# A change to a kernel

A Trainium2 kernel in Tile. Each change is traced through the code before it is run; then its result is given, and at the end why.

## The inputs

From the reference program:

~~~python
kernel_name = 'mk_conv_preact_d2_conv_nchw64_e1c7c7'
def setup_inputs(seed: int = 0):
    np.random.seed(seed)
    _w = jnp.asarray
    def _rec_inputs():
        import jax
        import jax.numpy as jnp
        _gk = jax.random.key(seed)
        x = -0.0006537 + 1.001 * jax.random.normal(jax.random.fold_in(_gk, 1), (4, 64, 96, 96), jnp.float32)
        return x
    x = _rec_inputs()
    def _L0_conv_setup():
        import jax, jax.numpy as jnp
        import numpy as np
        key = jax.random.key(seed)
        ks = jax.random.split(key, 10)
        B, C, H, W = (4, 64, 96, 96)
        C8 = C // 8
        R = C // 16
        s = 0.05
        return {'x': jax.random.normal(ks[0], (B, C, H, W), dtype=jnp.float32), 'wq': jax.random.normal(ks[1], (C8, C), dtype=jnp.float32) * s, 'bq': jnp.zeros((C8,), dtype=jnp.float32), 'wk': jax.random.normal(ks[2], (C8, C), dtype=jnp.float32) * s, 'bk': jnp.zeros((C8,), dtype=jnp.float32), 'wv': jax.random.normal(ks[3], (C, C), dtype=jnp.float32) * s, 'bv': jnp.zeros((C,), dtype=jnp.float32), 'ca_w1': jax.random.normal(ks[4], (R, C), dtype=jnp.float32) * s, 'ca_w2': jax.random.normal(ks[5], (C, R), dtype=jnp.float32) * s}
    _L0_conv_all = _L0_conv_setup()
    _L0_conv_in = {k: v for k, v in _L0_conv_all.items() if k in ('wq', 'bq', 'wk', 'bk', 'wv', 'bv', 'ca_w1', 'ca_w2', )}
    del _L0_conv_all
    def _L1_conv_setup():
        import jax, jax.numpy as jnp
        import numpy as np
        key = jax.random.key(seed)
        ks = jax.random.split(key, 5)
        B, C_in, C_out, H, W, k = (16, 64, 64, 256, 256, 16)
        scale = 1.0 / (C_in * C_out)
        return {'u': jax.random.normal(ks[0], (B, C_in, H, W), dtype=jnp.float32), 'W_pos_re': scale * jax.random.normal(ks[1], (C_in, C_out, k, k), dtype=jnp.float32), 'W_pos_im': scale * jax.random.normal(ks[2], (C_in, C_out, k, k), dtype=jnp.float32), 'W_neg_re': scale * jax.random.normal(ks[3], (C_in, C_out, k, k), dtype=jnp.float32), 'W_neg_im': scale * jax.random.normal(ks[4], (C_in, C_out, k, k), dtype=jnp.float32)}
    _L1_conv_all = _L1_conv_setup()
    _L1_conv_in = {k: v for k, v in _L1_conv_all.items() if k in ('W_pos_re', 'W_pos_im', 'W_neg_re', 'W_neg_im', )}
    del _L1_conv_all
    return {
        "x": x,
        "L0_conv_wq": _L0_conv_in["wq"],
        "L0_conv_bq": _L0_conv_in["bq"],
        "L0_conv_wk": _L0_conv_in["wk"],
        "L0_conv_bk": _L0_conv_in["bk"],
        "L0_conv_wv": _L0_conv_in["wv"],
        "L0_conv_bv": _L0_conv_in["bv"],
        "L0_conv_ca_w1": _L0_conv_in["ca_w1"],
        "L0_conv_ca_w2": _L0_conv_in["ca_w2"],
        "L1_conv_W_pos_re": _L1_conv_in["W_pos_re"],
        "L1_conv_W_pos_im": _L1_conv_in["W_pos_im"],
        "L1_conv_W_neg_re": _L1_conv_in["W_neg_re"],
        "L1_conv_W_neg_im": _L1_conv_in["W_neg_im"],
    }
~~~

## The kernel

This version passes the check below. Parts that the changes do not touch are left out, as marked.

~~~python
from contextlib import ExitStack
import concourse.bass as bass
import concourse.tile as tile
from concourse import mybir
from concourse._compat import with_exitstack
F32 = mybir.dt.float32
F32R = mybir.dt.float32r
AF = mybir.ActivationFunctionType
ALU = mybir.AluOpType
AX = mybir.AxisListType
PSUM = bass.MemoryType.PSUM
P = 128
B, C, H, W = 4, 64, 96, 96
N = H * W
HALF = N // 2
HIDDEN = B - 1
C8 = C // 8
R = C // 16
KW = 16
KH = 32
NB = 512
NBLK = HALF // NB
NKEY = 2 * NBLK
NCH = N // P
TILES = 2 * NCH
SIZE, HEAD = 7, 4
DIRECT = 12
AHEAD = 6 * SIZE
ALL = B * NBLK * TILES
ENGINES = {mybir.EngineType.PE, mybir.EngineType.Activation, mybir.EngineType.DVE}
LAG = 8
SIDE = 4
STRIP = 8 * W
SQ = 32
NSQ = H // SQ
NSTRIP = HALF // STRIP
ADDED = (4, 5)
APART, APART_LAST = 6, 4
GN_EPS = 1e-5
QK = 4 * C8
FIRST = {"wq": P, "wk": P, "wv": C + 2 * C8, "pav": P, "bq": 1, "bk": 1, "low": 2, "nhalf": 1,
         "bv": P, "bqk": 2 * C8}
SECOND = {"w1": R, "w2": P, "fw": 2 * KW, "fh": 4 * KH, "gh": 2 * H, "gw": 4 * W}
PLACE, _at = {}, 0
for _name, _n in {**FIRST, **SECOND}.items():
    PLACE[_name] = slice(_at, _at + _n)
    _at += _n
NCONST = _at
NFIRST = sum(FIRST.values())
NSLOT = 6
NEARLY = 12
NGROUP = 2
NPICK = 2
PICK = C + 4 * (NPICK - 1)
LATE = {"fw": NSQ * P, "fh": NGROUP * 2 * P, "pick": SIDE * PICK, "gh": 2 * P}
@with_exitstack
def tile_kernel(ctx: ExitStack, tc: tile.TileContext, x, cst, late, spec, out):
    nc = tc.nc
    xf = x.rearrange("b c (e h) w -> b e c (h w)", e=2)
    outf = out.rearrange("b c (e h) w -> b e c (h w)", e=2)
    def read(to, p, cols, queues):
        for e in range(2):
            queues[e].dma_start(to[bass.ts(e, C)], xf[p][e, :, cols])
    def write(p, cols, of, queues):
        for e in range(2):
            queues[e].dma_start(outf[p][e, :, cols], of[bass.ts(e, C)])
    const = ctx.enter_context(tc.tile_pool(name="const", bufs=1))
    xpool = ctx.enter_context(tc.tile_pool(name="xpool", bufs=1))
    small = ctx.enter_context(tc.tile_pool(name="small", bufs=2))
    dram = ctx.enter_context(tc.tile_pool(name="dram", bufs=1, space=bass.MemoryType.DRAM))
    cs = const.tile([P, NCONST], F32, tag="cs", name="cs")
    xs = []
    for p in range(B):
        xt = xpool.tile([P, HALF], F32, tag=f"x{p}", name=f"x{p}")
        step = NB if p == 0 else 3 * NB
        for s in range(HALF // step):
            cols = bass.ts(s, step)
            read(xt[:, cols], p, cols, (nc.sync, nc.scalar if p == 0 else nc.sync))
        if p == 0:
            nc.sync.dma_start(cs[:, :NFIRST], cst[:, :NFIRST])
        xs.append(xt)
    nc.sync.dma_start(cs[:, NFIRST:], cst[:, NFIRST:])
    vTs = [xpool.tile([P, NCH, C], F32, tag=f"vT{i}", name=f"vT{i}") for i in range(2)]
    def named(name, rows=P):
        return cs[:rows, PLACE[name]]
    pav, nhalf, low_sb = named("pav"), named("nhalf"), named("low")
    turn, moved = [0], [None, None]
    def evacuate(dst, src):
        turn[0] ^= 1
        if turn[0]:
            moved[0] = nc.vector.tensor_copy(dst, src)
        else:
            moved[1] = nc.scalar.copy(dst, src)
    def group_stats(stats, bank, name):
        mv = small.tile([P, 2], F32, tag=f"mv_{name}", name=f"mv_{name}", bufs=1)
        mr = small.tile([P, 2], F32, tag=f"mr_{name}", name=f"mr_{name}", bufs=1)
        t = small.tile([P, 1], F32, tag=f"t_{name}", name=f"t_{name}", bufs=1)
        d = small.tile([P, 1], F32, tag=f"d_{name}", name=f"d_{name}", bufs=1)
        def first():
            nc.vector.bn_aggr(mv, stats.rearrange("p s k -> p (s k)"))
        def second():
            shared()
            offset()
            spread_out()
        pm = []
        def shared():
            pm.append(bank(f"pm_{name}"))
            nc.tensor.matmul(pm[0][:, 0:1], pav, mv[:, 0:1], start=True, stop=True)
        def offset():
            nc.vector.tensor_copy(mr[:, 0:1], pm[0][:, 0:1])
            nc.vector.tensor_tensor(d, mv[:, 0:1], mr[:, 0:1], ALU.subtract)
        def spread_out():
            nc.vector.scalar_tensor_tensor(t, d, d, mv[:, 1:2], ALU.mult, ALU.add)
        def third():
            pv = bank(f"pv_{name}")
            nc.tensor.matmul(pv[:, 0:1], pav, t, start=True, stop=True)
            ve = small.tile([P, 1], F32, tag="ve", name=f"ve_{name}")
            nc.vector.tensor_scalar(ve, pv[:, 0:1], GN_EPS, None, ALU.add)
            nc.gpsimd.tensor_tensor(mr[:, 1:2], ve, nhalf, ALU.pow)
        if stats is None:
            return mr, [shared, offset, spread_out, third], mv
        return mr, [first, second, third], mv
    def normalize(dst, src, mr):
        nc.vector.tensor_scalar(dst, src, mr[:, 0:1], mr[:, 1:2], ALU.subtract, ALU.mult)
    def combine(p, s, gate, old):
        cols = bass.ts(s, STRIP)
        nc.vector.scalar_tensor_tensor(xs[p][:, cols], xs[p][:, cols], gate, old,
                                       ALU.mult, ALU.add)
    class Mixing:
        def __init__(self, n, bank, move):
            self.n, self.bank, self.move = n, bank, move
            self.u = KH * KW * 2 * n
            self.upad = 32 - SIDE * 2 * n
            self.vd = dram.tile([KH, SIDE * 2 * n, KW * C], F32, tag=f"vd{n}", name=f"vd_{n}")
        def spectrum(self):
            return self.ut[:, :self.u].rearrange("q (h k n s b) -> q n k h s b", h=KH, n=SIDE,
                                                 s=2, b=self.n)
        def constant_mode(self, b, rs):
            for part in range(2):
                rows = bass.ts(part, C)
                at = self.ut[rows, self.n * part + b:self.n * part + b + 1]
                nc.vector.tensor_tensor(at, at, rs[rows], ALU.add)
        def mix(self, q, half):
            pv = self.bank(f"pv_{self.n}_{q}_{half}")
            for k in range(2):
# ... lines 146 to 155 left out
            self.move(vm[:, :, bass.ts(half, 2 * C)], pv.rearrange("q (n m) -> q n m", n=SIDE))
        def keep(self, q, queue):
            for g in range(4):
                queue.dma_start(self.vd[4 * q + g],
                                self.vms[q][32 * g:32 * g + SIDE * 2 * self.n, :])
        def back(self, vt, to, first, rows, b, slot, n, parts, queue):
            M = KW // SIDE * C
            of = self.vd[first, (2 * n + slot) * self.n + b, n * M:(n + 1) * M]
            of = bass.AP(tensor=of.tensor, offset=of.offset,
                         ap=[[SIDE * 2 * self.n * KW * C, rows],
                             [2 * self.n * KW * C + M, parts], [1, M]])
            queue.dma_start(
                vt[to + first:to + first + rows, :parts * M].rearrange("h (n m) -> h n m", n=parts), of)
    class Hidden(Mixing):
        def __init__(self, bank, move, work):
            super().__init__(HIDDEN, bank, move)
            self.work = work
            self.rs, self.olds, self.xts = {}, {}, {}
            self.stats = [small.tile([P, 2 * NSTRIP, 6], F32, tag=f"stats1_{p}", bufs=1,
                                     name=f"stats1_{p}") for p in range(HIDDEN)]
            self.x1d = [dram.tile([P, HALF], F32, tag=f"x1_{p}", name=f"x1d_{p}")
                        for p in range(HIDDEN)]
            self.xd = dram.tile([NSTRIP, P, STRIP], F32, tag="xd", name="xd")
            self.ad = dram.tile([H, 2 * KW, C], F32, tag="ad", name="ad")
            self.zd = dram.tile([H, 2 * KW, HIDDEN, C], F32, tag="zd", name="zd")
        def fetch(self, p, s):
            self.olds[p, s] = self.work.tile([P, STRIP], F32, tag="old", bufs=2,
                                             name=f"old_{p}_{s}")
            read(self.olds[p, s], p, bass.ts(s, STRIP), (nc.sync, nc.sync))
        def result(self, p, s, gate):
            cols, old = bass.ts(s, STRIP), self.olds[p, s]
            if s + 1 < NSTRIP:
                self.fetch(p, s + 1)
            combine(p, s, gate, old)
            nc.sync.dma_start(self.x1d[p][:, cols], xs[p][:, cols])
            nc.vector.transpose(old, xs[p][:, cols])
            nc.sync.dma_start(self.xd[s], old)
            for i in (2 * s, 2 * s + 1):
                nc.vector.bn_stats(self.stats[p][:, i, :], xs[p][:, bass.ts(i, STRIP // 2)])
        def turned(self, p, s):
            self.xts[s] = self.work.tile([W, STRIP // W * P], F32, tag="xT", bufs=2,
                                         name=f"xT_{p}_{s}")
            for n in range(NSQ):
                nc.sync.dma_start(
                    self.xts[s][bass.ts(n, SQ), :].rearrange("w (h k c) -> w h k c", k=4, c=SQ),
                    self.xd[s].rearrange("(k w) (h n c) -> n w h k c", k=4, n=NSQ, c=SQ)[n])
        def stats_steps(self, p):
            mr, steps, _ = group_stats(self.stats[p], self.bank, f"l1_{p}")
            return steps + [lambda: self.spread(p, mr)]
        def spread(self, p, mr):
            rs = self.rs[p] = small.tile([P, 3], F32, tag="rs", name=f"rs_{p}")
            nc.vector.tensor_copy(rs[:, 0:1], mr[:, 1:2])
            nc.vector.tensor_scalar(rs[:, 1:2], mr[:, 1:2], -1.0, None, ALU.mult)
            nc.vector.tensor_scalar(rs[:, 2:3], mr[:, 0:1], mr[:, 1:2], float(-H),
                                    ALU.mult, ALU.mult)
        def along_w(self, p, m):
            pa = self.bank(f"pa_{p}_{m}")
            for g in range(4):
                nc.tensor.matmul(pa[bass.ts(g, 2 * KW), :], named("fw", W),
                                 self.xts[2 * m + g // 2][:, bass.ts(g % 2, NB)],
                                 start=True, stop=True)
            ae = self.work.tile([P, NB], F32, tag="ae", bufs=2, name=f"ae_{p}_{m}")
            self.move(ae, pa)
            if m == 0:
                self.ah = self.work.tile([P, 2 * KW * C], F32, tag="ah", name=f"ah_{p}")
# ... lines 221 to 226 left out
        def along_h(self, p):
# ... lines 228 to 240 left out
            t = self.work.tile([P, NB], F32, tag="ae", bufs=2, name=f"t_{p}")
# ... lines 242 to 248 left out
        def weights(self, rows):
            for h in rows:
                nc.sync.dma_start(self.wts[h], spec[h])
        def mixing(self, q, half):
            self.mix(q, half)
            if half == 0:
# ... lines 255 to 265 left out
        def back_h(self, e, half):
# ... lines 267 to 270 left out
                nc.tensor.matmul(pz[:H, i, :], named("gh")[rows, bass.ts(e, H)], vt[rows, :],
                                 start=True, stop=True)
            for i in range(2):
# ... lines 274 to 276 left out
                zt = self.work.tile([P, NB], F32, tag="ae", bufs=2, name=f"zt_{b}_{first}")
                self.move(zt[:H, :], pz[:H, i, :])
                nc.sync.dma_start(self.zd[:, ks, b, :],
                                  zt[:H, :].rearrange("h (k o) -> h k o", o=C))
            bs, first, n = ((slice(0, 2), e * KW + half * (KW // 2), KW // 2) if half < 2
                            else (slice(2, 3), e * KW, KW))
            for j in range(4):
                nc.sync.dma_start(
                    self.z[32 * j + first:32 * j + first + n, :, bs, :],
                    self.zd[j::4, first:first + n, bs, :].rearrange("h k b o -> k h b o"))
        def back_w(self, p, s):
            cols = bass.ts(s, STRIP)
            old = self.work.tile([P, STRIP], F32, tag="old", bufs=2, name=f"x1_{p}_{s}")
            nc.sync.dma_start(old, self.x1d[p][:, cols])
            py = self.banks(2)
            for i in range(2):
                for r in range(2):
                    rows, at = bass.ts(r, C), bass.ts(r, 2 * W)
                    for e in range(2):
                        nc.tensor.matmul(py[bass.ts(e, C), r, bass.ts(i, 2 * W)],
                                         self.z[rows, H // 8 * e + 2 * s + i, p, :],
                                         named("gw")[rows, at], start=True, stop=True)
            o = old.rearrange("p (i r m) -> p i r m", i=2, r=2)
            nc.vector.tensor_tensor(
                o, py[:, :, :4 * W].rearrange("p r (i m) -> p i r m", i=2), o, ALU.add)
            write(p, cols, old, (nc.sync, nc.sync))
    with tc.tile_pool(name="work", bufs=1) as work, \
            tc.tile_pool(name="kv", bufs=1) as kvp, \
            tc.tile_pool(name="q", bufs=2) as qp, \
            tc.tile_pool(name="att", bufs=1) as attp, \
            tc.tile_pool(name="ps_s", bufs=1, space=PSUM) as ps_s:
        banks = ps_s.tile([P, 8, NB], F32, tag="banks", name="banks")
        spare = [0]
        at = attp.tile([P, 14, NB], F32, tag="at", name="at")
        kT = kvp.tile([P, NKEY, 2, P], F32R, tag="kT", name="kT")
        split = [dram.tile([NBLK, QK, 3, NB], F32, tag=f"qk{p}", name=f"qk_{p}") for p in range(B)]
        NSTAGE = 8
        stage = work.tile([P, NSTAGE, NB // 2], F32, tag="stage", name="stage")
        def bank_a(name):
            return banks[:, spare[0], :]
        projected = [None]
        attended = [None]
        mark = [None]
        def low_or_high(dst, u, h, is_low):
            mark[0] = nc.vector.scalar_tensor_tensor(dst, h.bitcast(F32), is_low, u,
                                                     ALU.mult, ALU.add)
        def key_matmuls(p, s, side=0):
            pp = bank_a(f"pk_{p}_{s}")[:, bass.ts(side, NB // 2)]
            projected[0] = nc.tensor.matmul(pp, named("wk"), xs[p][:, bass.ts(s, NB // 2)],
                                            start=True, stop=True)
            return pp
        def key_splits(p, s, pp, ahead=False):
            shape = [P, NB // 2]
            u = qp.tile(shape, F32, tag="turned", name=f"full_k_{p}_{s}")
            h = qp.tile(shape, F32R, tag="t", name=f"high_k_{p}_{s}", bufs=1)
            if ahead:
                both(u, h, pp, named("bk"))
            else:
                nc.vector.tensor_scalar(u, pp, named("bk"), None, ALU.add)
                nc.vector.tensor_copy(h, u)
            low_or_high(kT[:, s, :, :], u.rearrange("p (m h) -> p h m", h=2),
                        h.rearrange("p (m h) -> p h m", h=2), low_sb[:, 1:2])
        def both(u, h, pp, bias):
            nc.scalar.activation(u, pp, AF.Identity, bias=bias)
            nc.vector.tensor_copy(h, u)
        def keys(p, s):
            key_splits(p, s, key_matmuls(p, s))
        def values_of(p, s, width=C + 2 * C8):
# ... lines 345 to 355 left out
            def values():
                for b in range(2):
                    nc.vector.tensor_tensor(
                        vTs[p % 2][:, 8 * s:8 * s + 8, :].rearrange(
                            "p (a h b) m -> p b a h m", h=2, b=2)[:, b],
                        pp[:, b, :, :C].rearrange("p (a h) m -> p a h m", h=2),
                        named("bv")[:, :C].unsqueeze(1).unsqueeze(1).to_broadcast([P, 2, 2, C]),
                        ALU.add)
            if width == C:
                return values
            u = qp.tile([P, 2, 4, 2 * C8], F32, tag="u", name=f"u_{p}_{s}")
# ... lines 367 to 372 left out
            def rest():
                t = qp.tile([P, 3, 2, 2, QK], F32R, tag="t", name=f"t_{p}_{s}", bufs=1)
# ... lines 375 to 384 left out
                turned = qp.tile([P, 3, 2, NB // 8], F32, tag="turned", name=f"turned_{p}_{s}")
# ... lines 386 to 393 left out
        def known_keys(p, s):
            come = stage[:, s % NSTAGE, :]
            for r in range(4):
                nc.gpsimd.dma_start(come[bass.ts(r, QK), :],
                                    split[p][s // 2][:, r // 2, bass.ts(s % 2, NB // 2)])
            return lambda: nc.vector.tensor_copy(
                kT[:, s, :, :], come.rearrange("p (m h) -> p h m", h=2))
        def queries(p, n):
            q = qp.tile([P, NB], F32R, tag="q", name=f"q_{p}_{n}")
            for i in range(8):
                nc.sync.dma_start(
                    q[bass.ts(i, QK // 2), :].bitcast(F32),
                    split[p][n][bass.ts(i // 2 % 2, QK // 2), 2, :])
            return q
        def first_queries():
            pq = bank_a("pq_first")
            projected[0] = nc.tensor.matmul(pq, named("wq"), xs[0][:, :NB], start=True, stop=True)
            q = qp.tile([P, NB], F32R, tag="q", name="q_first")
            def splits():
                qu, qh = at[:, 12, :], at[:, 13, :].bitcast(F32R)
                both(qu, qh, pq, named("bq"))
                low_or_high(q, qu, qh, low_sb[:, 0:1])
            return q, splits
        def energies(t):
            for i in range(total[t] - sizes[t], total[t]):
                r = 32 * (i % 4)
                nc.tensor.matmul(banks[:, bank_of(i), :],
                                 kT[r:r + 32, i % TILES // 8, i // 4 % 2, :],
                                 ask[i // TILES][r:r + 32, :], start=True, stop=True)
        def bank_of(i):
            return order[burst[i]][i - total[burst[i]] + sizes[burst[i]]]
        def parts(t):
            head = heads[t]
            for lo, part in ((0, order[t][:head]), (head, order[t][head:])):
                if part:
                    yield 7 * (t % 2) + lo, min(part), len(part)
        def place(i):
            of, bank, _ = next(p for p in parts(burst[i]) if p[1] <= bank_of(i) < p[1] + p[2])
            return of + bank_of(i) - bank
        def sigmoids(t):
            for of, bank, n in parts(t):
                nc.scalar.activation(at[:, of:of + n, :], banks[:, bank:bank + n, :], AF.Sigmoid)
        def values_times(t):
            h = done[t - 1] if t else 0
            while h < done[t]:
                n = 1 if h % 2 or h + 1 == done[t] else 2
                yield h // 2, slice(h % 2 * NB // 2, (h % 2 + n) * NB // 2)
                h += n
# ... lines 442 to 456 left out
        def stats_of(p):
            stats = small.tile([P, NBLK, 6], F32, tag=f"stats0_{p}", bufs=1, name=f"stats0_{p}")
            mr, steps, mv = group_stats(stats, bank_a, f"l0_{p}")
            each = [lambda s=s: nc.vector.bn_stats(stats[:, s, :], xs[p][:, bass.ts(s, NB)])
                    for s in range(NBLK)]
            norm = [lambda s=s: normalize(xs[p][:, bass.ts(s, NB)], xs[p][:, bass.ts(s, NB)], mr)
                    for s in range(NBLK)]
            return each + steps, norm, mv
        sums = [small.tile([P, NBLK], F32, tag=f"sums{p}", bufs=1, name=f"sums_{p}") for p in range(B)]
        maxs = [small.tile([P, NBLK], F32, tag=f"maxs{p}", bufs=1, name=f"maxs_{p}") for p in range(B)]
        def after(p):
            f = small.tile([P, 2], F32, tag=f"f{p}", bufs=1, name=f"f_{p}")
            top = small.tile([C, 1], F32, tag=f"top{p}", bufs=1, name=f"top_{p}")
            hid = small.tile([R, 2], F32, tag=f"hid{p}", bufs=1, name=f"hid_{p}")
            gate = small.tile([P, 1], F32, tag=f"gate{p}", bufs=1, name=f"gate_{p}")
            def means():
                tot = small.tile([P, 1], F32, tag="tot", name=f"tot_{p}")
                nc.vector.tensor_reduce(f[:, 1:2], maxs[p], AX.X, ALU.max)
                nc.vector.tensor_copy(top, f[C:, 1:2])
                nc.vector.tensor_reduce(tot, sums[p], AX.X, ALU.add)
                nc.vector.tensor_tensor(f[:C, 1:2], f[:C, 1:2], top, ALU.max)
                nc.vector.tensor_scalar(f[:, 0:1], tot, 1.0 / HALF, None, ALU.mult)
            def hidden():
                ph = bank_a(f"ph_{p}")
                nc.tensor.matmul(ph[:R, 1:2], named("w1", C), f[:C, 1:2], start=True, stop=True)
                nc.tensor.matmul(ph[:R, 0:1], named("w1"), f[:, 0:1], start=True, stop=True)
                nc.vector.tensor_scalar(hid[:, 0:1], ph[:R, 0:1], 0.5, 0.0, ALU.mult, ALU.max)
                nc.vector.tensor_scalar(hid[:, 1:2], ph[:R, 1:2], 0.0, None, ALU.max)
            def gates():
                pg = bank_a(f"pg_{p}")
                projected[0] = nc.tensor.matmul(pg[:, 0:2], named("w2", R), hid,
                                                start=True, stop=True)
                gsum = small.tile([P, 1], F32, tag="gsum", name=f"gsum_{p}")
                nc.vector.tensor_reduce(gsum, pg[:, 0:2], AX.X, ALU.add)
                nc.scalar.activation(gate, gsum, AF.Sigmoid)
            return gate, [means, hidden, gates], f
        def warm(s, n=NB // 2):
            nc.tensor.matmul(banks[:, 7, :n], xs[0][:, s * NB:s * NB + P], xs[0][:, s * NB:s * NB + n],
                             start=True, stop=True)
        table = small.tile([P, 1], F32, tag="t", name="table")
# ... lines 497 to 499 left out
        with tc.manual_schedule(engines=ENGINES):
# ... lines 501 to 514 left out
            first_keys = key_matmuls(0, 0)
            key_splits(0, 0, first_keys, True)
            spare[0] = 3
            q, split_queries = first_queries()
# ... lines 519 to 524 left out
            for s in (1, 2):
                key_splits(0, s, next_keys[s - 1], True)
        together, alone, ends = {}, {}, {}
        def end(t, step):
            ends.setdefault(t, []).append(step)
        def arrive(t, p, s):
            come = []
            end(t, lambda: come.append(known_keys(p, s)))
            end(t + (2 if p == 0 else 6), lambda: come[0]())
        again = []
        def bring(s):
            if s == 0:
                again.append(xpool.tile([P, HALF], F32, tag="vT0", name="again"))
            cols = bass.ts(s, STRIP)
            read(again[0][:, cols], B - 1, cols, (nc.sync, nc.sync))
        chain, ready, started = [], [0], [0]
        def follow(own, step, wait=1, since=0):
            chain.append((own, step, wait, since))
        early = []
        def fetch():
            held = xpool.tile([P, N], F32, tag="x0", name="w_early")
            early.extend(held[:, bass.ts(i, KW * C)] for i in range(9))
            for i, w in enumerate(early):
                nc.gpsimd.dma_start(w, spec[NSLOT + i])
        l1 = Hidden(bank_a, lambda dst, src: nc.vector.tensor_copy(dst, src), work)
        l1.banks = lambda n: banks[:, spare[0]:spare[0] + n, :]
        places = {}
        def home(p):
            places[p] = xpool.tile([P, HALF], F32, tag=f"x{p}", name=f"ws{p}")
# ... lines 554 to 565 left out
        def fetch(p):
            held = xpool.tile([P, HALF], F32, tag=f"x{p}", name=f"w_early_{p}")
            for i in range(4):
                w = held[:, bass.ts(i, KW * C)]
                nc.gpsimd.dma_start(w, spec[NSLOT + len(early)])
                early.append(w)
        def second_layer(p, first):
# ... lines 573 to 591 left out
            def room():
                vt = work.tile([P, 2 * KW * C], F32, tag="ah", name="vt_hidden")
                l1.vt, l1.vt2 = vt[:, :KW * C], vt[:, KW * C:][:, :KW // 2 * C]
# ... lines 595 to 611 left out
        def bank_order(few, odd, n):
            if way < 0:
                odd = not odd
            if few:
                a = [4, 5, 6, 3, 2, 1]
            elif n == HEAD:
                a = [4, 5, 6, 7, 3, 2, 1] if odd else [3, 4, 5, 6, 2, 1, 0]
            else:
                a = [5, 6, 7, 4, 3, 2, 1] if odd else [4, 5, 6, 3, 2, 1, 0]
                if way > 0 and n:
                    a[4:] = a[:3:-1]
            return a if way > 0 else [7 - bank for bank in a]
# ... lines 624 to 697 left out
        T = len(sizes)
        burst = [t for t, size in enumerate(sizes) for _ in range(size)]
        assert not chain and renewed == asked == B * NBLK, (chain, renewed, asked)
        with tc.manual_schedule(engines=ENGINES):
# ... lines 702 to 705 left out
            for t in range(T):
# ... lines 707 to 711 left out
                items = list(values_times(t))
                old = sum(1 for pair, _ in items if t and 2 * pair < total[t - 1])
                attend(items[:old])
                if t + 1 < T:
                    sigmoids(t + 1)
                at_work = next((i for i in range(old, len(items)) if sum(
                    c.stop - c.start for _, c in items[:i]) >= heads[min(t + 1, T - 1)] * NB // 2), len(items))
                attend(items[old:at_work])
                i, put_by = 0, []
                for size, step in together.get(t, ()):
# ... lines 722 to 729 left out
                    for step in put_off:
                        step()
                    put_off = []
        spare[0] = 7
        gate, steps, f = after(B - 1)
        with tc.issue_after(attended[0].ins):
            for n in (NB, NB // 2):
                nc.tensor.matmul(banks[:, 3, :n], cs[:, :P], cs[:, :n], start=True, stop=True)
        for step in steps:
            step()
    with tc.tile_pool(name="tail", bufs=1, reuse_waits="tile") as tail, \
            ExitStack() as banks:
        def psum(name, bufs=1):
            return banks.enter_context(
                tc.tile_pool(name=name, bufs=bufs, space=PSUM, reuse_waits="tile"))
        def place_of(tag, name):
            return tail.tile([P, KW * C], F32, tag=tag, name=name)
        def weight(h, to, queue):
            wts[h] = to
            queue.dma_start(to, spec[h])
        p, again = B - 1, again[0]
        x1 = xs[p]
        wts = {NSLOT + i: w for i, w in enumerate(early)}
        for h in range(NSLOT - 4):
            weight(h, place_of(f"w{h}", f"w_{h}"), nc.gpsimd)
        lc = tail.tile([P, sum(LATE.values())], F32, tag="late", name="lc")
        nc.gpsimd.dma_start(lc, late)
        w_mid = tail.tile([P, 4 * KW * C], F32, tag="z", name="w_mid")
        for i in range(4):
            weight(NSLOT - 4 + i, w_mid[:, bass.ts(i, KW * C)], nc.gpsimd)
        parts, at = {}, 0
        for name, n in LATE.items():
            parts[name] = lc[:, at:at + n]
            at += n
        fh = parts["fh"].rearrange("q (n s m) -> q n s m", n=NGROUP, s=2)
        picks = parts["pick"].rearrange("q (n m) -> q n m", n=SIDE)
        gh = parts["gh"].rearrange("q (e m) -> q e m", e=2)
        late_rows = iter(range(NSLOT + NEARLY, KH))
        last_v = xpool.tile([P, HALF], F32, tag=f"vT{p % 2}", name="w_late")
        for i in range(4):
            weight(next(late_rows), last_v[:, bass.ts(i, KW * C)], nc.sync)
        def occupy(n, behind, pd, cols=NB):
            with tc.issue_after(behind.ins):
                for _ in range(n):
                    nc.tensor.matmul(pd[:, :cols], cs[:, :P], cs[:, :cols], start=True, stop=True)
        small_bank = psum("ps_m")
        bank_m = lambda name: small_bank.tile([P, NB], F32, tag="m", name=name)
        l1 = Mixing(1, bank_m, evacuate)
        l1.wts = wts
        idle = small_bank.tile([P, NB], F32, tag="idle", name="idle")
        occupy(3, projected[0], idle)
        mr, steps, mv = group_stats(None, bank_m, "l1_last")
        less = small.tile([P, 1], F32, tag="less", name="less")
        squares = small.tile([P, NSTRIP], F32, tag="squares", name="squares")
        pa_bank, pu_bank = psum("ps_w", 2), psum("ps_u")
        pu = pu_bank.tile([P, NB], F32, tag="u", name="pu_last")
        along_w, along_h = [], []
        for n in range(NGROUP):
            along_w.append(pa_bank.tile([P, 2 * NB], F32, tag="a", name=f"pa_{n}"))
            with tc.issue_after(projected[0].ins):
                nc.tensor.matmul(along_w[n][:, 3 * NB // 2:], cs[:, :P], cs[:, :NB // 2],
                                 start=True, stop=True)
        for s in ADDED:
            cols = bass.ts(s, STRIP)
            nc.scalar.activation(x1[:, cols], x1[:, cols], AF.Copy, scale=gate)
            nc.gpsimd.dma_start(x1[:, cols], again[:, cols], accum_op=ALU.add)
        def strip(s):
            cols = bass.ts(s, STRIP)
            xt = place_of(f"t{s % 4}", f"xt_{s}")[:, :STRIP]
            nc.vector.transpose(xt, x1[:, cols])
            if s == 0:
                nc.vector.scalar_tensor_tensor(mv[:, 0:1], f[:, 0:1], gate, stats0[p][2][:, 0:1],
                                               ALU.mult, ALU.add)
                nc.vector.tensor_scalar(less, mv[:, 0:1], -1.0, None, ALU.mult)
            nc.scalar.activation(again[:, cols], x1[:, cols], AF.Square, bias=less,
                                 accum_out=squares[:, s:s + 1])
            n, i = divmod(s, NSTRIP // NGROUP)
            v = xt.rearrange("q (h n c) -> q n h c", n=NSQ, c=SQ)
            for k in range(NSQ):
                nc.tensor.matmul(along_w[n][:, bass.ts(i, STRIP // NSQ)],
                                 parts["fw"][:, bass.ts(k, P)], v[:, k],
                                 start=(k == 0), stop=(k == NSQ - 1))
        def rows_turned(n):
            a = place_of(f"a{n}", f"a_{n}")
            nc.vector.transpose(a, along_w[n].rearrange("q (h c) -> q c h", c=SQ))
            along_h.append(a.rearrange("q (c s k) -> q s c k", s=2, k=KW))
        def rows(n):
            for part in range(2):
                l1.last = nc.tensor.matmul(pu, fh[:, n, part], along_h[n][:, part],
                                           start=(n == 0 and part == 0),
                                           stop=(n == NGROUP - 1 and part == 1))
        l1.ut = tail.tile([P, l1.u + l1.upad], F32, tag="u", name="u_1")
        nc.gpsimd.memset(l1.ut[:, l1.u:], 0.0)
        u = l1.spectrum()[..., 0]
        lo, hi = slice(0, C), slice(C, P)
        t = place_of("s", "t")[:, :NB]
        turned = t.rearrange("q (n k h) -> q n k h", n=SIDE, h=KH)
        less_constant = small.tile([P, 1], F32, tag="const", name="less_constant")
        with tc.manual_schedule(engines=ENGINES):
            for s in range(NSTRIP):
                if s not in ADDED:
                    combine(p, s, gate, again[:, bass.ts(s, STRIP)])
                strip(s)
                if s in (1, 3):
                    steps[s // 2]()
            var = small.tile([P, 1], F32, tag="var", name="var")
            rows_turned(0)
            rows(0)
            nc.vector.tensor_reduce(var, squares, AX.X, ALU.add)
            nc.vector.tensor_scalar(mv[:, 1:2], var, 1.0 / HALF, None, ALU.mult)
            steps[2]()
            steps[3]()
            rows_turned(1)
            rows(1)
            nc.vector.tensor_scalar(less_constant, mr[:, 0:1], mr[:, 1:2], float(-H),
                                    ALU.mult, ALU.mult)
            nc.vector.transpose(t, pu.rearrange("q (c k) -> q k c", k=KW))
            for h in (slice(0, 8), slice(8, KH)):
                nc.scalar.activation(u[:, :, :, h, 0], turned[:, :, :, h], AF.Copy,
                                     scale=mr[:, 1:2])
                for to, of in ((lo, hi), (hi, lo)):
                    nc.vector.tensor_scalar(
                        u[to, :, :, h, 1], turned[of, :, :, h], mr[of, 1:2],
                        -1.0 if to == lo else 1.0, ALU.mult, ALU.mult)
                if h.start == 0:
                    l1.constant_mode(0, less_constant)
        occupy(2, l1.last, idle)
        for s in range(4):
            weight(next(late_rows), place_of(f"t{s}", f"w_t{s}"), nc.sync)
        for i in range(4):
            weight(next(late_rows), again[:, bass.ts(i, KW * C)], nc.sync)
        for n in range(NGROUP):
            weight(next(late_rows), place_of(f"a{n}", f"w_a{n}"), nc.sync)
        l1.vms = [tail.tile([P, KW * C], F32, tag="vm", bufs=4, name=f"vm_{q}")
                  for q in range(4)] + early[:4]
        banks.close()
        mix_bank = psum("ps_v", 1)
        l1.bank = lambda name: mix_bank.tile([P, NB], F32, tag="v", name=name, bufs=6)
        vt = place_of("w0", "vt")[:, :NB]
        last = KH // 4 - 1
        for q in range(KH // 4):
            l1.mix(q, 0)
            l1.mix(q, 1)
            if q <= last - NPICK:
                l1.keep(q, nc.sync)
            if q == 3:
                nc.gpsimd.memset(vt, 0.0)
            for first, rows_of, behind in ((0, 16, last - 1), (16, 16 - 4 * NPICK, last)):
                if q == behind:
                    with tc.issue_after(moved[1].ins):
                        for half in range(2):
                            for slot in range(2):
                                l1.back(vt, 64 * half + 32 * slot, first, rows_of, 0, slot,
                                        2 * half, 2, (nc.scalar, nc.sync)[slot])
        picked = mix_bank.tile([P, NB], F32, tag="picked", bufs=1, name="picked")
        M = KW // SIDE * C
        for n in range(2):
            for q in range(last - NPICK + 1, last + 1):
                for half in range(2):
                    at = 4 * (last - q)
                    l1.last = nc.tensor.matmul(
                        picked[bass.ts(half, C), bass.ts(n, M)],
                        picks[:, 2 * half + n, at:at + C], l1.vms[q][:, bass.ts(2 * half + n, M)],
                        start=(q == last - NPICK + 1), stop=(q == last))
        nc.vector.tensor_tensor(vt, picked, vt, ALU.add)
        occupy(1, l1.last, mix_bank.tile([P, NB], F32, tag="v", name="idle_v", bufs=6), NB // 2)
        banks.close()
        pz_bank, py_bank = psum("ps_z"), psum("ps_y", 2)
        pz = pz_bank.tile([P, 4, NB], F32, tag="z", name="pz_last")
        for i in range(2):
            for e in range(2):
                for half in range(2):
                    rows_of = bass.ts(half, 2 * KH)
                    moved[0] = nc.tensor.matmul(
                        pz[:, 2 * e + half, :].rearrange("q (k o) -> q k o", o=C)[
                            :, :, bass.ts(i, C // 2)],
                        gh[rows_of, e, :], vt[rows_of, :].rearrange("q (k o) -> q k o", o=C)[
                            :, :, bass.ts(i, C // 2)], start=True, stop=True)
        z = tail.tile([P, C, SQ], F32, tag="z", name="z_last")
        for i in range(4):
            cols = bass.ts(i, C // 4)
            nc.vector.transpose(z[:, cols, :],
                                pz.rearrange("q x (k o) -> q o (x k)", o=C)[:, cols, :])
        occupy(2, moved[0], py_bank.tile([P, 2, NB], F32, tag="y", name="idle_y")[:, 0])
        for s in range(NSTRIP):
            for part in ([0], [1]) if s == 0 else ([0, 1],):
                py = py_bank.tile([P, 2, NB], F32, tag="y", name=f"py_{s}_{part[0]}")
                for n, i in enumerate(part):
                    for r in range(2):
                        rows_of = bass.ts(r, C)
                        for e in range(2):
                            nc.tensor.matmul(
                                py[bass.ts(e, C), r, bass.ts(n, 2 * W)],
                                z[rows_of, :, H // 8 * e + 2 * s + i],
                                named("gw")[rows_of, bass.ts(r, 2 * W)], start=True, stop=True)
                n = len(part)
                cols = slice(s * STRIP + part[0] * STRIP // 2,
                             s * STRIP + (part[0] + n) * STRIP // 2)
                o = x1[:, cols].rearrange("q (i r m) -> q i r m", r=2, m=2 * W)
                nc.vector.tensor_tensor(
                    o, py[:, :, :2 * W * n].rearrange("q r (i m) -> q i r m", i=n), o, ALU.add)
                write(p, cols, x1[:, cols], (nc.sync, nc.scalar))
def _constants(l0):
    import numpy as np
    kh = np.r_[0:KH // 2, H - KH // 2:H]
    kw = np.arange(KW)
    tw = 2 * np.pi * ((np.arange(W)[:, None] * kw) % W) / W
    th = 2 * np.pi * ((np.arange(H)[:, None] * kh) % H) / H
    cw, sw, ch, sh = np.cos(tw), np.sin(tw), np.cos(th), np.sin(th)
    ortho = 1.0 / np.sqrt(H * W)
    twice = np.where(kw == 0, 1.0, 2.0)[:, None] * ortho
    row = np.arange(P)
    half = row // C
    a = np.zeros((P, NCONST), np.float32)
    def put(name, what, rows=slice(0, P)):
        a[rows, PLACE[name]] = what
    for name, w, bias in (("wq", "wq", "bq"), ("wk", "wk", "bk")):
        for col in range(P):
            b, o = (col // 32 % 2 if w == "wq" else col // C), col // 2 % C8
            a[b * C:(b + 1) * C, PLACE[name].start + col] = l0[w][o]
            a[col, PLACE[bias].start] = l0[bias][o]
    for b in range(2):
        rows = slice(b * C, (b + 1) * C)
        at = PLACE["wv"].start
        for i, w in enumerate(("wv", "wq", "wk")):
# ... lines 955 to 962 left out
    put("bv", np.tile(l0["bv"], 2)[None, :])
# ... lines 964 to 967 left out
    by_half = np.arange(H).reshape(2, H // 2).T.ravel()
    put("fh", np.concatenate([-ch, sh, ch, -sh], 1)[by_half], slice(0, H))
    gh = [np.concatenate([ch.T, -sh.T], 0), np.concatenate([sh.T, ch.T], 0)]
    put("gh", np.tile(np.concatenate(gh, 1), (2, 1)))
    put("gw", np.kron(np.eye(4), np.concatenate([twice * cw.T, -twice * sw.T], 0)))
    fw = np.concatenate([cw, -sw], 1) * ortho
    b = [np.kron(np.eye(4), fw[n * SQ:(n + 1) * SQ]) for n in range(NSQ)]
    lines = H // 2 // NGROUP
    for n in range(NGROUP):
        for c, s in ((ch, sh), (sh, -ch)):
            m = np.zeros((2, 2, SQ, 2, 2, KH))
            for e in range(2):
                of = e * (H // 2) + n * lines + np.arange(lines)
                for k in range(2):
                    m[e, k, :lines, 0, k], m[e, k, :lines, 1, k] = c[of], s[of]
            b.append(m.reshape(P, P))
    for n in range(SIDE):
        pick = np.zeros((P, PICK))
        for g in range(4):
            for slot in range(2):
                pick[32 * g + 2 * n + slot, 32 * slot + KH - 4 + g] = 1.0
        b.append(pick)
    fours = np.zeros((2 * KH, 2, 4, SQ))
    fours[..., :H // 4] = np.concatenate(gh, 1).reshape(2 * KH, 2, H // 4, 4).transpose(0, 1, 3, 2)
    b.append(np.tile(fours.reshape(2 * KH, 2 * P), (2, 1)))
    return a, np.concatenate(b, 1).astype(np.float32)
def kernel(**inputs):
    import numpy as np
    import concourse.bacc as bacc
    from concourse.bass_utils import run_bass_kernel_spmd
    given = {k: np.asarray(a) for k, a in inputs.items()}
    l0 = {k[len("L0_conv_"):]: a for k, a in given.items() if k.startswith("L0_conv_")}
    rows = [np.stack([given[f"L1_conv_W_{s}_re"], given[f"L1_conv_W_{s}_im"]])
            .transpose(3, 0, 1, 4, 2) for s in ("pos", "neg")]
    cst, late = _constants(l0)
    sent = {
        "x": given["x"],
        "cst": cst,
        "late": late,
        "spec": np.concatenate(rows).reshape(KH, P, KW * C),
    }
    nc = bacc.Bacc("TRN2", target_bir_lowering=False, num_devices=1)
    arrays, args = {}, []
    for name, a in sent.items():
        arrays[f"in_{name}_dram"] = np.ascontiguousarray(a)
        args.append(nc.dram_tensor(f"in_{name}_dram", a.shape, mybir.dt.from_np(a.dtype),
                                   kind="ExternalInput").ap())
    args.append(nc.dram_tensor("out_0_dram", (B, C, H, W), F32, kind="ExternalOutput").ap())
    with tile.TileContext(nc) as tc:
        tile_kernel(tc, *args)
    r = run_bass_kernel_spmd(nc, [arrays], core_ids=[0])
    return r.results[0]["out_0_dram"]
~~~

## The check

Each version is built for the chip and then run in the instruction-level simulator with its race detector on. The run must end, and the outputs must be finite and agree with the reference within bounds. A version can fail by a data race, a semaphore race, a deadlock, NaN or inf, wrong values, a read of memory that it has not written, or a refusal by the build. The simulator fills memory that was never written with NaN and refuses most reads of bytes that still belong to an earlier tile. Tile gives a tile its slot at its first write; tiles of one tag take their slots in the order in which the code first writes them, while other ready work may be reordered; a deadlock over slots is found when the kernel is built.

## Change 1, to the kernel above

~~~diff
--- before.py
+++ after.py
@@ -24,7 +24,7 @@
 NCH = N // P
 TILES = 2 * NCH
 SIZE, HEAD = 7, 4
-DIRECT = 12
+DIRECT = 8
 AHEAD = 6 * SIZE
 ALL = B * NBLK * TILES
 ENGINES = {mybir.EngineType.PE, mybir.EngineType.Activation, mybir.EngineType.DVE}
@@ -52,18 +52,16 @@
 NGROUP = 2
 NPICK = 2
 PICK = C + 4 * (NPICK - 1)
-LATE = {"fw": NSQ * P, "fh": NGROUP * 2 * P, "pick": SIDE * PICK, "gh": 2 * P}
+LATE = {"fw": NSQ * P, "fh": NGROUP * 2 * P, "pick": SIDE * PICK, "gh": 2 * P, "gw": 4 * W}
 @with_exitstack
 def tile_kernel(ctx: ExitStack, tc: tile.TileContext, x, cst, late, spec, out):
     nc = tc.nc
     xf = x.rearrange("b c (e h) w -> b e c (h w)", e=2)
     outf = out.rearrange("b c (e h) w -> b e c (h w)", e=2)
-    def read(to, p, cols, queues):
-        for e in range(2):
-            queues[e].dma_start(to[bass.ts(e, C)], xf[p][e, :, cols])
-    def write(p, cols, of, queues):
-        for e in range(2):
-            queues[e].dma_start(outf[p][e, :, cols], of[bass.ts(e, C)])
+    def read(to, p, cols, queue):
+        queue.dma_start(to, xf[p][:, :, cols])
+    def write(p, cols, of, queue):
+        queue.dma_start(outf[p][:, :, cols], of)
     const = ctx.enter_context(tc.tile_pool(name="const", bufs=1))
     xpool = ctx.enter_context(tc.tile_pool(name="xpool", bufs=1))
     small = ctx.enter_context(tc.tile_pool(name="small", bufs=2))
@@ -75,7 +73,7 @@
         step = NB if p == 0 else 3 * NB
         for s in range(HALF // step):
             cols = bass.ts(s, step)
-            read(xt[:, cols], p, cols, (nc.sync, nc.scalar if p == 0 else nc.sync))
+            read(xt[:, cols], p, cols, nc.sync)
         if p == 0:
             nc.sync.dma_start(cs[:, :NFIRST], cst[:, :NFIRST])
         xs.append(xt)
@@ -181,7 +179,7 @@
         def fetch(self, p, s):
             self.olds[p, s] = self.work.tile([P, STRIP], F32, tag="old", bufs=2,
                                              name=f"old_{p}_{s}")
-            read(self.olds[p, s], p, bass.ts(s, STRIP), (nc.sync, nc.sync))
+            read(self.olds[p, s], p, bass.ts(s, STRIP), nc.sync)
         def result(self, p, s, gate):
             cols, old = bass.ts(s, STRIP), self.olds[p, s]
             if s + 1 < NSTRIP:
@@ -299,7 +297,7 @@
             o = old.rearrange("p (i r m) -> p i r m", i=2, r=2)
             nc.vector.tensor_tensor(
                 o, py[:, :, :4 * W].rearrange("p r (i m) -> p i r m", i=2), o, ALU.add)
-            write(p, cols, old, (nc.sync, nc.sync))
+            write(p, cols, old, nc.sync)
     with tc.tile_pool(name="work", bufs=1) as work, \
             tc.tile_pool(name="kv", bufs=1) as kvp, \
             tc.tile_pool(name="q", bufs=2) as qp, \
@@ -536,7 +534,7 @@
             if s == 0:
                 again.append(xpool.tile([P, HALF], F32, tag="vT0", name="again"))
             cols = bass.ts(s, STRIP)
-            read(again[0][:, cols], B - 1, cols, (nc.sync, nc.sync))
+            read(again[0][:, cols], B - 1, cols, nc.sync)
         chain, ready, started = [], [0], [0]
         def follow(own, step, wait=1, since=0):
             chain.append((own, step, wait, since))
@@ -733,7 +731,7 @@
         spare[0] = 7
         gate, steps, f = after(B - 1)
         with tc.issue_after(attended[0].ins):
-            for n in (NB, NB // 2):
+            for n in (NB, NB, NB // 4):
                 nc.tensor.matmul(banks[:, 3, :n], cs[:, :P], cs[:, :n], start=True, stop=True)
         for step in steps:
             step()
@@ -777,7 +775,6 @@
         l1 = Mixing(1, bank_m, evacuate)
         l1.wts = wts
         idle = small_bank.tile([P, NB], F32, tag="idle", name="idle")
-        occupy(3, projected[0], idle)
         mr, steps, mv = group_stats(None, bank_m, "l1_last")
         less = small.tile([P, 1], F32, tag="less", name="less")
         squares = small.tile([P, NSTRIP], F32, tag="squares", name="squares")
@@ -787,8 +784,10 @@
         for n in range(NGROUP):
             along_w.append(pa_bank.tile([P, 2 * NB], F32, tag="a", name=f"pa_{n}"))
             with tc.issue_after(projected[0].ins):
-                nc.tensor.matmul(along_w[n][:, 3 * NB // 2:], cs[:, :P], cs[:, :NB // 2],
-                                 start=True, stop=True)
+                filled = nc.tensor.matmul(along_w[n][:, 3 * NB // 2:], cs[:, :P], cs[:, :NB // 2],
+                                          start=True, stop=True)
+        occupy(1, filled, idle)
+        occupy(1, filled, idle, NB // 2)
         for s in ADDED:
             cols = bass.ts(s, STRIP)
             nc.scalar.activation(x1[:, cols], x1[:, cols], AF.Copy, scale=gate)
@@ -838,8 +837,8 @@
             nc.vector.tensor_reduce(var, squares, AX.X, ALU.add)
             nc.vector.tensor_scalar(mv[:, 1:2], var, 1.0 / HALF, None, ALU.mult)
             steps[2]()
+            rows_turned(1)
             steps[3]()
-            rows_turned(1)
             rows(1)
             nc.vector.tensor_scalar(less_constant, mr[:, 0:1], mr[:, 1:2], float(-H),
                                     ALU.mult, ALU.mult)
@@ -874,13 +873,13 @@
                 l1.keep(q, nc.sync)
             if q == 3:
                 nc.gpsimd.memset(vt, 0.0)
-            for first, rows_of, behind in ((0, 16, last - 1), (16, 16 - 4 * NPICK, last)):
+            for first, rows_of, behind, queue in ((0, 16, last - 3, nc.gpsimd),
+                                                  (16, 16 - 4 * NPICK, last - 2, nc.sync)):
                 if q == behind:
-                    with tc.issue_after(moved[1].ins):
-                        for half in range(2):
-                            for slot in range(2):
-                                l1.back(vt, 64 * half + 32 * slot, first, rows_of, 0, slot,
-                                        2 * half, 2, (nc.scalar, nc.sync)[slot])
+                    for half in range(2):
+                        for slot in range(2):
+                            l1.back(vt, 64 * half + 32 * slot, first, rows_of, 0, slot,
+                                    2 * half, 2, queue)
         picked = mix_bank.tile([P, NB], F32, tag="picked", bufs=1, name="picked")
         M = KW // SIDE * C
         for n in range(2):
@@ -892,24 +891,23 @@
                         picks[:, 2 * half + n, at:at + C], l1.vms[q][:, bass.ts(2 * half + n, M)],
                         start=(q == last - NPICK + 1), stop=(q == last))
         nc.vector.tensor_tensor(vt, picked, vt, ALU.add)
-        occupy(1, l1.last, mix_bank.tile([P, NB], F32, tag="v", name="idle_v", bufs=6), NB // 2)
+        occupy(1, l1.last, mix_bank.tile([P, NB], F32, tag="v", name="idle_v", bufs=6))
         banks.close()
         pz_bank, py_bank = psum("ps_z"), psum("ps_y", 2)
-        pz = pz_bank.tile([P, 4, NB], F32, tag="z", name="pz_last")
+        z = tail.tile([P, C, SQ], F32, tag="z", name="z_last")
         for i in range(2):
+            pz = pz_bank.tile([P, 4, NB // 2], F32, tag=f"z{i}", name=f"pz_{i}")
             for e in range(2):
                 for half in range(2):
                     rows_of = bass.ts(half, 2 * KH)
                     moved[0] = nc.tensor.matmul(
-                        pz[:, 2 * e + half, :].rearrange("q (k o) -> q k o", o=C)[
-                            :, :, bass.ts(i, C // 2)],
-                        gh[rows_of, e, :], vt[rows_of, :].rearrange("q (k o) -> q k o", o=C)[
-                            :, :, bass.ts(i, C // 2)], start=True, stop=True)
-        z = tail.tile([P, C, SQ], F32, tag="z", name="z_last")
-        for i in range(4):
-            cols = bass.ts(i, C // 4)
-            nc.vector.transpose(z[:, cols, :],
-                                pz.rearrange("q x (k o) -> q o (x k)", o=C)[:, cols, :])
+                        pz[:, 2 * half + e, :], gh[rows_of, e, :],
+                        vt[rows_of, :].rearrange("q (k o) -> q k o", o=C)[:, :, bass.ts(i, C // 2)],
+                        start=True, stop=True)
+            for n in range(2):
+                cols = slice(i * C // 2 + n * C // 4, i * C // 2 + (n + 1) * C // 4)
+                nc.vector.transpose(z[:, cols, :], pz.rearrange(
+                    "q x (k o) -> q o (x k)", o=C // 2)[:, bass.ts(n, C // 4), :])
         occupy(2, moved[0], py_bank.tile([P, 2, NB], F32, tag="y", name="idle_y")[:, 0])
         for s in range(NSTRIP):
             for part in ([0], [1]) if s == 0 else ([0, 1],):
@@ -921,14 +919,14 @@
                             nc.tensor.matmul(
                                 py[bass.ts(e, C), r, bass.ts(n, 2 * W)],
                                 z[rows_of, :, H // 8 * e + 2 * s + i],
-                                named("gw")[rows_of, bass.ts(r, 2 * W)], start=True, stop=True)
+                                parts["gw"][rows_of, bass.ts(r, 2 * W)], start=True, stop=True)
                 n = len(part)
                 cols = slice(s * STRIP + part[0] * STRIP // 2,
                              s * STRIP + (part[0] + n) * STRIP // 2)
                 o = x1[:, cols].rearrange("q (i r m) -> q i r m", r=2, m=2 * W)
                 nc.vector.tensor_tensor(
                     o, py[:, :, :2 * W * n].rearrange("q r (i m) -> q i r m", i=n), o, ALU.add)
-                write(p, cols, x1[:, cols], (nc.sync, nc.scalar))
+                write(p, cols, x1[:, cols], (nc.sync, nc.scalar)[(s + part[0]) % 2])
 def _constants(l0):
     import numpy as np
     kh = np.r_[0:KH // 2, H - KH // 2:H]
@@ -990,6 +988,8 @@
     fours = np.zeros((2 * KH, 2, 4, SQ))
     fours[..., :H // 4] = np.concatenate(gh, 1).reshape(2 * KH, 2, H // 4, 4).transpose(0, 1, 3, 2)
     b.append(np.tile(fours.reshape(2 * KH, 2 * P), (2, 1)))
+    by_half = np.arange(2 * KW).reshape(2, 2, KW // 2).transpose(1, 0, 2).ravel()
+    b.append(np.kron(np.eye(4), np.concatenate([twice * cw.T, -twice * sw.T], 0)[by_half]))
     return a, np.concatenate(b, 1).astype(np.float32)
 def kernel(**inputs):
     import numpy as np
~~~

### Trace

1. The hunks, in order.
- `DIRECT` 12 to 8; no printed line uses it.
- `LATE` gains `"gw": 4 * W`; `lc` grows by 384 floats, 1536 bytes a partition.
- `read`/`write` become one DMA over 128 partitions against `xf[p][:, :, cols]` and `outf[p][:, :, cols]`; five callers adapt.
- Filler matmuls on `banks[:, 3]`: widths 512, 512, 128.
- `occupy(3, ...)` becomes two fillers on `idle` behind `filled`.
- `rows_turned(1)` moves before `steps[3]()`.
- `l1.back` moves from q = 6, 7 to q = 4, 5, on gpsimd and sync, without `issue_after`.
- `idle_v` filler widens to 512.
- `pz` becomes two tiles `[P, 4, 256]`, tags `z0`, `z1`, slot `2 * half + e`; `z` is declared earlier.
- The last matmuls use `parts["gw"]`; the write queue alternates.
- `_constants` appends a row-permuted `gw`.

2. Merged DMA. `xf[p][:, :, cols]` has shape [2, 64, n]; the SBUF side has [128, n]. The old code put half e on partitions 64e to 64e+63, so partition = 64e + c, the row-major order of (e, c). Counts and order agree. The Trainium skill, DMA: Bandwidth & Descriptors, says the engine count is the largest k dividing the slowest dimension of both patterns: 2 and 128 give k = 2. Each engine then has 64 rows, far below 65,535 descriptors. Does the builder accept sides of different rank? `self.xts[s][...]` pairs equal ranks, and `self.vd[4 * q + g]` does too, so no printed line settles it. This stays an open build risk, not a finding.

3. `DIRECT` is consumed only in lines left out; no verdict rests on it.

4. Fillers. `cs[:, :n]` with n at most 512: NFIRST = 128+128+80+128+1+1+2+1+128+16 = 613, all loaded by `cs[:, :NFIRST]`. Outputs stay within one bank. Bank 3 differs from `spare[0] = 7`. `idle` has its own tag and is never read. Its first write now follows the writes to `along_w[0]` and `along_w[1]`, in another pool with two slots for two tiles, so neither slot waits on the other. `filled` is a matmul result like `projected[0]`, so `.ins` is valid. The removed `occupy(3)` carried only an issue-order edge. `idle_v` takes one of six `v` slots as before, full width 512 floats.

5. Reorder in the manual schedule. `steps[3]` is `third`: matmul on `t` from `steps[2]`, then `ve`, then `mr[:, 1:2]`. `rows_turned(1)` reads `along_w[1]`, completed by strips 3 to 5 and the filler at columns 768 to 1023. Vector order: `steps[2]`, transpose, `ve`. Tensor order: `rows(0)`, `pv` matmul, `rows(1)`. The transpose waits on earlier strip matmuls and the filler; `pv` waits on `t`; `rows(1)` waits on the transpose. No cycle forms.

6. `l1.back` timing. last = 7; `keep` runs for q ≤ 5 and writes `vd[4q + g]`.
- First group: first = 0, 16 rows, reads `vd` rows 0 to 15, written by keep(0..3). Issued at q = 4, after them.
- Second group: first = 16, rows = 16 − 8 = 8, reads rows 16 to 23, written by keep(4) and keep(5). Issued at q = last − 2 = 5. In the loop body `l1.keep(q, nc.sync)` precedes the `for first, ...` block, so keep(5) is traced first.
- `nc.gpsimd.memset(vt, 0.0)` at q = 3 precedes both groups; rows 24 to 31 of each 32 keep zero for the `picked` add.

Sharing the sync queue does not order the read of `vd` after the write by keep(5); the order must come from Tile's dependency on `vd`. The source is the hand-built `bass.AP(tensor=of.tensor, ...)`, which names the tile's tensor, and it spans rows first to first+rows−1 with step 8·1024. A tracker by tensor or by range sees the overlap with keep(5). The removed `issue_after` was an issue edge on one engine, not a completion wait; for the sync half it gave nothing. A gpsimd DMA from DRAM to SBUF in fp32 is legal, with 16 × 2 runs of 1 KiB. `vt` takes tag `w0` at q = 3, unchanged.

7. `pz` space. Each tile is 4 × 256 × 4 = 4096 bytes, two banks; two tags give four. `py` is 2 banks × 2 slots = four. Total 8, exactly the eight banks, as before.

8. Row tiles in a bank. `rows_of` is partitions 0–63 for half 0 and 64–127 for half 1: two row tiles. The Trainium skill, PSUM — Partial Sum Buffer, warns that different row tiles writing one bank collide. Slot x = 2·half + e sits at byte 1024x: half 0 gives x = 0, 1, bytes 0 to 2047, first bank; half 1 gives x = 2, 3, second bank. Each bank sees a single row tile. Both matmuls in a bank use `start=True, stop=True`; the second clears bits, not data, and nothing accumulates, so the first result survives. All four slots are written on 128 partitions before the transposes. Vector reads of `pz_0` overlapping tensor writes to `pz_1` fall in different banks.

9. Layout of `z`. The moving operand is `vt[rows_of]` as [64, 8, 32]: 256 columns (k, o), matching the output slot. The view `q o (x k)` with o = 32 gives [128, 32, 32]; merging is valid since x steps 256 = 8 × 32. Slice n takes 16 channels; `cols` is 32i + 16n to +16: (0,0) 0–15, (0,1) 16–31, (1,0) 32–47, (1,1) 48–63. Channels agree and cover `z` wholly. The transposed index lands on partitions. Old index j = 8(2e + half) + k = 16e + kw, with kw = 8·half + k. New index j' = 16·half + 8e + k.

10. Permuted `gw`. `arange(32).reshape(2, 2, 8)[e, half, k]` = 16e + 8·half + k; the transpose gives order [half, e, k]. So row j' = 16·half + 8e + k holds old row 16e + 8·half + k. Checks: j' = 8 (half 0, e 1) gives 16; j' = 16 gives 8; j' = 31 gives 31. This matches step 9. The `kron` with eye(4) gives [128, 384], appended last, and `"gw"` is last in `LATE`: 384+512+272+256+384 = 1808 columns on both sides. `nc.gpsimd.dma_start(lc, late)` writes all of it before use. `back_w` keeps `named("gw")` with its unchanged layout.

11. Tag `z` in `tail`. `w_mid` holds the single slot; its readers are the mix matmuls of weight rows 2 to 5. `z` is first written by the transpose after `pz_0`, which depends on `vt` and hence on the mixing. Declaring it earlier takes no slot, so the release precedes the need. The SBUF total cannot be formed from the printed lines; growth is 1.5 KiB in a design that already borrows many slots.

12. Final writes. Each `cols` range is disjoint; queue index (s + part[0]) % 2 runs 0, 1, 1, 0, 1, 0, 1, always valid.

13. Weighing. No printed line leads to a certain fault. Open risks, in order: refusal of the unequal-rank DMA or of SBUF space at build, then an unseen effect of `DIRECT`. The riskiest new access is the read of `vd` rows 16 to 23 at q = 5, closed by `l1.keep(q, nc.sync)` standing earlier in the same trip. The forecast is a pass.

Verdict before the run: it passes the check (chance of passing: 66 in 100).

### Result

The version passed the check. It also gave the right result on a Trainium2 chip.

## Why change 1 passed

A near version failed with a data race:

~~~text
PsumBankConflict: PSUM bank conflict (core 0): PE WRITE(pz_0_16124) and the earlier PE WRITE(pz_0_16124) both use PSUM bank 0, partitions 0-31, and nothing orders them: the earlier instruction is PE instruction #12215 and engine PE is only synchronized with PE instructions through #12213. PSUM collision: two Tensor Engine matmuls from different row tiles (stationary operands at SBUF partitions 0 and 64, tiling mode 64x128) write the same PSUM bank quadrant (partitions 0-127 and 0-127) without ordering. The PE array runs different row tiles of one tiling mode concurrently; on trn2 this is NRT error 1004 (PSUM_COLLISION) at 4 or more fp32 columns per matmul and silently wrong sums at 1-2 colum [cut]
~~~

From that version to this one:

~~~diff
--- before.py
+++ after.py
@@ -53,5 +53,5 @@
 NPICK = 2
 PICK = C + 4 * (NPICK - 1)
-LATE = {"fw": NSQ * P, "fh": NGROUP * 2 * P, "pick": SIDE * PICK, "gh": 2 * P}
+LATE = {"fw": NSQ * P, "fh": NGROUP * 2 * P, "pick": SIDE * PICK, "gh": 2 * P, "gw": 4 * W}
 @with_exitstack
 def tile_kernel(ctx: ExitStack, tc: tile.TileContext, x, cst, late, spec, out):
@@ -902,5 +902,5 @@
                     rows_of = bass.ts(half, 2 * KH)
                     moved[0] = nc.tensor.matmul(
-                        pz[:, 2 * e + half, :], gh[rows_of, e, :],
+                        pz[:, 2 * half + e, :], gh[rows_of, e, :],
                         vt[rows_of, :].rearrange("q (k o) -> q k o", o=C)[:, :, bass.ts(i, C // 2)],
                         start=True, stop=True)
@@ -920,5 +920,5 @@
                                 py[bass.ts(e, C), r, bass.ts(n, 2 * W)],
                                 z[rows_of, :, H // 8 * e + 2 * s + i],
-                                named("gw")[rows_of, bass.ts(r, 2 * W)], start=True, stop=True)
+                                parts["gw"][rows_of, bass.ts(r, 2 * W)], start=True, stop=True)
                 n = len(part)
                 cols = slice(s * STRIP + part[0] * STRIP // 2,
@@ -989,4 +989,6 @@
     fours[..., :H // 4] = np.concatenate(gh, 1).reshape(2 * KH, 2, H // 4, 4).transpose(0, 1, 3, 2)
     b.append(np.tile(fours.reshape(2 * KH, 2 * P), (2, 1)))
+    by_half = np.arange(2 * KW).reshape(2, 2, KW // 2).transpose(1, 0, 2).ravel()
+    b.append(np.kron(np.eye(4), np.concatenate([twice * cw.T, -twice * sw.T], 0)[by_half]))
     return a, np.concatenate(b, 1).astype(np.float32)
 def kernel(**inputs):
~~~

The weak place is the new `pz` tile, `[P, 4, NB // 2]` in F32. A slot is 256 × 4 = 1024 bytes, so each 2 KiB bank now holds two slots; the kernel before the change gave each 512-float slot its own bank. The operands at `rows_of` start at partition 0 or 64, two row tiles.

The near version wrote `pz[:, 2 * e + half, :]`: for e = 0, half 0 took slot 0 and half 1 slot 1, both in the first bank. That fits the message: two PE writes to `pz_0_16124`, bank 0, stationary operands at partitions 0 and 64, with #12215 unordered. The Trainium skill, PSUM — Partial Sum Buffer, states the rule, and the message agrees: different row tiles may not write one bank at the same time.

`pz[:, 2 * half + e, :]` puts half 0 in slots 0 and 1, half 1 in slots 2 and 3: one row tile a bank. The index that the transpose moves to partitions becomes 16·half + 8e + k, so `parts["gw"]`, with rows taken `[by_half]` and its `LATE` entry, keeps the values right. The new slot order with `named("gw")` is not run; it would likely give wrong values.

The trace in hindsight. Step 8 decided it, with steps 9 and 10 closing the layout. The last step ranked the `vd` read at q = 5 as riskiest; the near version's failure lay in the `pz` slots instead. The result settles the doubts of steps 2, 3 and 11: the unequal-rank DMA built, SBUF had room, and `DIRECT = 8` did no harm. Step 3 deferred to left-out lines. Step 11 rested on the left-out body of `mix` for the readers of `w_mid`, and step 6 on a guess about tracking of the hand-built `bass.AP`; the race detector raised nothing there.

To carry over. When a PSUM tile's slots shrink below one 2 KiB bank, map each slot to its bank and check that matmuls of one tiling mode whose operands start at different partitions never write the same bank quadrant without ordering. If the slot order changes for that, check that the constant consumed downstream is permuted to match.
